# A change to a kernel

A Trainium2 kernel in raw Bass. Each change is traced through the code before it is run; then its result is given, and at the end why.

## The inputs

The reference program's inputs, by name, type and shape:

~~~text
L0_attn_emb: float32 [8, 512, 256]
L0_attn_W1: float32 [256, 256]
L0_attn_W2: float32 [256, 256]
L0_attn_W3: float32 [256, 256]
L0_attn_Wo: float32 [256, 256]
L0_ffn_gate_w: float32 [2, 256]
L0_ffn_w1: float32 [2, 256, 1024]
L0_ffn_b1: float32 [2, 1024]
L0_ffn_w2: float32 [2, 1024, 256]
L0_ffn_b2: float32 [2, 256]
L0_ffn_sw1: float32 [256, 1024]
L0_ffn_sb1: float32 [1024]
L0_ffn_sw2: float32 [1024, 256]
L0_ffn_sb2: float32 [256]
L1_attn_Wq: float32 [256, 1024]
L1_attn_Wk: float32 [256, 256]
L1_attn_Wv: float32 [256, 256]
L1_attn_Wo: float32 [1024, 256]
L1_ffn_w_gate: float32 [704, 256]
L1_ffn_w_up: float32 [704, 256]
L1_ffn_w_down: float32 [256, 704]
~~~

## The kernel

This version passes the check below. Parts that the changes do not touch are left out, as marked.

~~~python
import concourse.bass as bass
from concourse import mybir
from contextlib import ExitStack
F32 = mybir.dt.float32
F32R = mybir.dt.float32r
ALU = mybir.AluOpType
ACT = mybir.ActivationFunctionType
AX = mybir.AxisListType
UPTO = 6
P = 128
NBATCH, SEQ, D = 8, 512, 256
TT = SEQ // P
KD = D // P
HID = 1024
# ... lines 15 to 20 left out
INTER, BLK = 704, 16
RW = 88
CH = INTER // 2
KI = [(0, 128), (128, 128), (256, 128), (384, 128), (512, 96), (608, 96)]
XB, HB, WB = TT * D // BLK, INTER // BLK, INTER // RW * D // BLK
STEP = 2.0 ** 22
H1, KV1, D1 = 16, 4, 64
QT1 = SEQ // P
S1 = H1 * QT1
TL1 = 9
WQKV = (H1 + 2 * KV1) * D1
# ... lines 32 to 46 left out
class Layout:
    def __init__(self, arena, start, end):
        self.arena, self.at, self.end = arena, start, end
    def take(self, *dims):
        n = 1
        for d in dims:
            n *= d
        view = arena_view(self.arena, self.at, *dims)
        self.at += n
        assert self.at <= self.end, (self.at, self.end)
        return view
def macaron(nc, emb, l0, ffn0, l1, ffn1, tables, out):
    with ExitStack() as ctx:
# ... lines 60 to 62 left out
        ident = sb("ident", [P, P], F32)
# ... lines 64 to 72 left out
        R_ELEMS, F_ELEMS = 32128, 12416
        rounded = sb("rounded", [P, R_ELEMS], F32R)
        plain = sb("plain", [P, F_ELEMS], F32)
        psum = ctx.enter_context(nc.psum_tensor("psum", [P, 8, 512], F32))
        common = {n: ctx.enter_context(nc.semaphore(n)) for n in ("consts", "x_in", "out")}
        LN_SEMS = "ln_stat ln_mv ln_var ln_rstd xn"
# ... lines 79 to 102 left out
        def matmul3(out_, w_hi, w_lo, v_hi, v_lo, start, stop):
            nc.tensor.matmul(out_, w_hi, v_hi, start=start, stop=False)
            nc.tensor.matmul(out_, w_hi, v_lo, start=False, stop=False)
            return nc.tensor.matmul(out_, w_lo, v_hi, start=False, stop=stop)
        class Routed:
            R = Layout(rounded, 0, R_ELEMS)
            F = Layout(plain, 0, F_ELEMS)
# ... lines 110 to 112 left out
            xT_hi, xT_lo = R.take(KD, SEQ), R.take(KD, SEQ)
            h_hi, h_lo = R.take(NH, SEQ), R.take(NH, SEQ)
            raw = F.take(2, KD * HID)
# ... lines 116 to 119 left out
            y_sb = F.take(KD, SEQ)
            h_ps = psum[:, 0:2, :]
            y_ps = psum[:, 2:4, :]
            xT_ps = psum[:, 4:6, :]
            yT_ps = psum[:, 6:8, :].rearrange("p a (t d) -> p (a t) d", d=D)
            SEMS = ("rows raw0 raw1 w_hi w_lo cols gate_d gate_hi gate_lo " + LN_SEMS +
# ... lines 126 to 149 left out
        def routed_scalar(act, S):
            R_ = Routed
            def xT_hi(b):
                act.wait_ge(S["xT_ps"], b + 1)
                act.wait_ge(S["h_ps"], STEPS * b)
                for k in range(KD):
                    nc.scalar.activation(R_.xT_hi[:, k, :], R_.xT_ps[:, k, :], ACT.Copy).then_inc(S["xT_hi"], 1)
# ... lines 157 to 160 left out
            def batch(b, final):
                for s in range(STEPS):
                    if s < 2 * HJ:
                        act.wait_ge(S["h_masked"], 2 * HJ * b + s + 1)
                        src = R_.h_masked[:, s % 2, :]
                    else:
                        act.wait_ge(S["h_ps"], STEPS * b + s + 1)
                        src = R_.h_ps[:, s % 2, :]
                    act.wait_ge(S["h_lo"], STEPS * b + max(s - 1, 0))
                    act.wait_ge(S["l2"], STEPS * b + max(s - NH + 1, 0))
                    nc.scalar.activation(R_.h_full[:, s % 2, :], src, ACT.Relu, bias=bias_t[:, s:s + 1])
                    nc.scalar.activation(R_.h_hi[:, s % NH, :], src, ACT.Relu,
                                         bias=bias_t[:, s:s + 1]).then_inc(S["h_hi"], 1)
                if not final:
                    xT_hi(b + 1)
                act.wait_ge(S["l2"], STEPS * (b + 1))
                act.wait_ge(S["yT_ps"], b)
                for k in range(KD):
                    nc.scalar.activation(R_.y_sb[:, k, :], R_.y_ps[:, k, :], ACT.Identity,
                                         bias=y_bias[:, k:k + 1], scale=0.5).then_inc(S["y_sb"], 1)
# ... lines 181 to 185 left out
            def batch(b):
                ln_gpsimd(pool, S, b)
# ... lines 188 to 190 left out
        def routed_vector(dve, S):
            R_ = Routed
# ... lines 193 to 213 left out
            def xT_lo(b):
                for k in range(KD):
                    dve.wait_ge(S["xT_hi"], KD * b + k + 1)
                    nc.vector.tensor_tensor(R_.xT_lo[:, k, :], R_.xT_ps[:, k, :], R_.xT_hi[:, k, :].bitcast(F32),
                                            ALU.subtract).then_inc(S["xT_lo"], 1)
            ln_vector(dve, S, 0, R_.xn, xn_free)
            xT_lo(0)
            def batch(b, final):
                dve.wait_ge(S["gate_ps"], b + 1)
                nc.vector.tensor_scalar(R_.mask[:, 0, :], R_.xT_ps[:, 0, :], 0.0, None, ALU.is_le)
                nc.vector.tensor_scalar(R_.mask[:, 1, :], R_.xT_ps[:, 0, :], 0.0, None,
                                        ALU.is_gt).then_inc(S["mask"], 1)
                dve.wait_ge(S["mask"], b + 1)
                for s in range(STEPS + 1):
                    if s < 2 * HJ:
                        dve.wait_ge(S["h_ps"], STEPS * b + s + 1)
                        nc.vector.tensor_tensor(R_.h_masked[:, s % 2, :], R_.h_ps[:, s % 2, :],
                                                R_.mask[:, s // HJ, :], ALU.mult).then_inc(S["h_masked"], 1)
                    if s >= 1:
                        q, n = (s - 1) % 2, (s - 1) % NH
                        dve.wait_ge(S["h_hi"], STEPS * b + s)
                        nc.vector.tensor_tensor(R_.h_lo[:, n, :], R_.h_full[:, q, :],
                                                R_.h_hi[:, n, :].bitcast(F32), ALU.subtract).then_inc(S["h_lo"], 1)
                    if s == 4 and not final:
                        ln_vector(dve, S, b + 1, R_.xn, xn_free)
                if not final:
                    xT_lo(b + 1)
                dve.wait_ge(S["yT_ps"], b + 1)
                for h in range(2):
                    xs = x[:, bass.ds(b * TT + 2 * h, 2), :]
                    nc.vector.tensor_tensor(xs, xs, R_.yT_ps[:, 2 * h:2 * h + 2, :],
                                            ALU.add).then_inc(S["x_new"], 1)
# ... lines 246 to 249 left out
        def routed_tensor(pe, S):
            R_ = Routed
            pe.wait_ge(S["rows"], 5 * 16)
            nc.tensor.transpose(psum[:, 0, 0:34], R_.rows[0:34, :], ident[0:34, 0:34]).then_inc(S["cols"], 1)
            def transpose_x(b):
                pe.wait_ge(S["xn"], b + 1)
                pe.wait_ge(S["mask"], b)
                for k in range(KD):
                    for t in range(TT):
                        last = nc.tensor.transpose(R_.xT_ps[:, k, t * P:(t + 1) * P],
                                                   R_.xn[:, t, k * P:(k + 1) * P], ident[:, :])
                last.then_inc(S["xT_ps"], 1)
# ... lines 262 to 264 left out
            def layer1(b, s):
# ... lines 266 to 272 left out
                for k in range(KD):
                    cols = slice(j * P, (j + 1) * P)
# ... lines 275 to 277 left out
            def layer2(b, s):
                e, j = s // HJ, s % HJ
                pe.wait_ge(S["h_lo"], STEPS * b + s + 1)
                for k in range(KD):
                    cols = slice(k * P, (k + 1) * P)
# ... lines 283 to 285 left out
            def batch(b, final):
                pe.wait_ge(S["xT_lo"], KD * (b + 1))
                for k in range(KD):
                    last = matmul3(R_.xT_ps[:, 0, :], R_.gate_hi[:, k, :], R_.gate_lo[:, k, :],
                                   R_.xT_hi[:, k, :], R_.xT_lo[:, k, :], k == 0, k == KD - 1)
                last.then_inc(S["gate_ps"], 1)
                for s in range(STEPS + LAG):
                    if s < STEPS:
                        layer1(b, s)
                    if s >= LAG:
                        layer2(b, s - LAG)
                    if s == 12 and not final:
                        transpose_x(b + 1)
                pe.wait_ge(S["y_sb"], KD * (b + 1))
                pe.wait_ge(S["x_new"], 2 * b)
                for t in range(TT):
                    for k in range(KD):
                        last = nc.tensor.transpose(R_.yT_ps[:, t, k * P:(k + 1) * P],
                                                   R_.y_sb[:, k, t * P:(t + 1) * P], ident[:, :])
                last.then_inc(S["yT_ps"], 1)
# ... lines 306 to 309 left out
        class Attn0:
            R = Layout(rounded, 0, R_ELEMS)
            F = Layout(plain, 0, F_ELEMS)
# ... lines 313 to 315 left out
            xT_hi, xT_lo = R.take(KD, SEQ), R.take(KD, SEQ)
# ... lines 317 to 321 left out
            pT_hi, pT_lo = R.take(QT0, SEQ), R.take(QT0, SEQ)
            on_hi, on_lo = R.take(QT0, D), R.take(QT0, D)
            prob = F.take(2, QT0, SEQ)
            xn = F.take(TT, D)
            roped = F.take(TT, 2 * D)
            by_cos, by_sin = F.take(2 * D), F.take(2 * D)
            cos, sin = F.take(2 * D), F.take(2 * D)
# ... lines 329 to 331 left out
            raw = prob[:, 0].rearrange("p a (t d) -> p a t d", d=D)
# ... lines 333 to 337 left out
            pT_ps = psum[:, 4:6, :]
# ... lines 339 to 342 left out
            SEMS = ("raw tables sel zero w_ps w_hi w_lo pick " + LN_SEMS + " xT_ps xT_hi xT_lo qk_ps qk_sb rope_t roped"
                    " v_ps v_hi v_lo flat_ps flat_hi flat_lo stack_ps stack_act stack_dve s_ps neg_max prob pT_ps"
                    " pT_hi pT_lo av o_sb oT_ps o_red r_sum on on_hi on_lo mix_ps x_new")
            MOMENTS, NORMALISE, X_T, PROJECT = 1, 4, (7, 10), (13, 17, 21, 25)
# ... lines 347 to 352 left out
        def attn0_gpsimd(pool, S):
# ... lines 354 to 357 left out
            def early(b):
                ln_gpsimd(pool, S, b)
                sin = A.sin.rearrange("p (n a) -> p n a", a=2)
                by_sin = A.by_sin.rearrange("p (n a) -> p n a", a=2)
# ... lines 362 to 371 left out
                    nc.gpsimd.tensor_tensor(qk, A.by_cos, A.by_sin, ALU.add).then_inc(S["roped"], 1)
# ... lines 373 to 375 left out
        def attn0_scalar(act, S):
# ... lines 377 to 385 left out
            def xT_hi(b, k):
                act.wait_ge(S["xT_ps"], KD * b + k + 1)
                act.wait_ge(S["v_ps"], TT * b)
                nc.scalar.activation(A.xT_hi[:, k, :], A.early_ps, ACT.Copy).then_inc(S["xT_hi"], 1)
# ... lines 390 to 397 left out
            def batch(b, first, final):
# ... lines 399 to 411 left out
                for n in range(0, NSTACK0, 2):
                    act.wait_ge(S["stack_ps"], NSTACK0 * b + n + 1)
                    dst, src = stack_move(n)
# ... lines 415 to 448 left out
        def v_moves(v, ps, t):
            for hp in range(2):
                for c2 in range(2):
                    src = ps[64 * hp:64 * hp + 64, t, :].rearrange("p (a c d) -> p c a d", c=2, d=D0)[:, c2]
# ... lines 453 to 457 left out
        def attn0_vector(dve, S):
# ... lines 459 to 461 left out
            for e in range(2):
                for j in range(QT0):
                    for half in range(2):
                        for c2 in range(2):
                            src = A.raw[:, 3, e, :].rearrange("p (t c) -> p c t", c=8)[:, 2 * j + c2]
                            at = 64 * c2 + 32 * half
# ... lines 468 to 488 left out
            def xT_lo(b, k):
                dve.wait_ge(S["xT_hi"], KD * b + k + 1)
                nc.vector.tensor_tensor(A.xT_lo[:, k, :], A.early_ps, A.xT_hi[:, k, :].bitcast(F32),
                                        ALU.subtract).then_inc(S["xT_lo"], 1)
# ... lines 493 to 562 left out
        def attn0_tensor(pe, S):
# ... lines 564 to 579 left out
            def transpose_x(b, k):
                if k == 0:
                    pe.wait_ge(S["xn"], b + 1)
                pe.wait_ge(S["xT_lo"], KD * b + k)
                for t in range(TT):
                    last = nc.tensor.transpose(A.early_ps[:, t * P:(t + 1) * P], A.xn[:, t, k * P:(k + 1) * P],
                                               ident[:, :])
                last.then_inc(S["xT_ps"], 1)
            def project(ps, w_hi, w_lo, t):
                cols = slice(t * P, (t + 1) * P)
                for k in range(KD):
                    last = matmul3(ps, A.xT_hi[:, k, cols], A.xT_lo[:, k, cols], w_hi[:, k, :], w_lo[:, k, :],
                                   k == 0, k == KD - 1)
                return last
# ... lines 594 to 597 left out
            def mix(b):
                pe.wait_ge(S["on_lo"], b + 1)
                for e in range(2):
                    for half in range(2):
                        for j in range(QT0):
                            cols = slice(e * P, (e + 1) * P)
# ... lines 604 to 685 left out
        class Fp4:
            R = Layout(rounded, 0, R_ELEMS)
            F = Layout(plain, 0, F_ELEMS)
            wg_hi, wg_lo = R.take(KD, 2 * INTER), R.take(KD, 2 * INTER)
            wd_hi, wd_lo = R.take(len(KI), D), R.take(len(KI), D)
            xT_hi, xT_lo = R.take(TT, KD, P), R.take(TT, KD, P)
# ... lines 692 to 712 left out
            xT_ps = psum[:, 7, 0:KD * P]
            SEMS = ("raw wq w_abs wv w_ps w_hi w_lo " + LN_SEMS + " xq x_abs xv xT_ps xT_hi xT_lo g_ps u_ps silu"
# ... lines 715 to 718 left out
        def quantise_scale(dve, sem, n, v, amax, scale, inv, back):
# ... lines 720 to 727 left out
            nc.vector.scalar_tensor_tensor(blocks(v), blocks(v), (1.0 - 2.0 ** -22) / STEP, wide, ALU.mult,
                                           ALU.mult).then_inc(sem, 1)
        def quantise_round(dve, sem, n, v, size):
            nc.vector.scalar_tensor_tensor(v, size, 1.5, v, ALU.max, ALU.add).then_inc(sem, 1)
            dve.wait_ge(sem, n + 5)
            nc.vector.scalar_tensor_tensor(v, size, 1.5, v, ALU.max, ALU.subtract).then_inc(sem, 1)
# ... lines 734 to 736 left out
        def fp4_weights():
            F_ = Fp4
            flat = (lambda v: v.rearrange("p a b -> p (a b)"))
            return [flat(F_.raw_g)[0:RW], flat(F_.raw_u)[0:RW], F_.raw_d[:, 0, :], F_.raw_d[:, 1, :]]
        def fp4_sync(sp, S):
            F_ = Fp4
            wg, wu, wd = ffn1
            sp.dma_start(F_.raw_g[0:RW], wg.rearrange("(t p) d -> p t d", p=RW)).then_inc(S["raw"], 16)
            sp.dma_start(F_.raw_u[0:RW], wu.rearrange("(t p) d -> p t d", p=RW)).then_inc(S["raw"], 16)
            sp.dma_start(F_.raw_d, wd.rearrange("(t p) n -> p t n", p=P)).then_inc(S["raw"], 16)
        def fp4_scalar(act, S):
            F_ = Fp4
# ... lines 749 to 752 left out
            for n in range(8):
                act.wait_ge(S["w_ps"], n + 1)
                nc.scalar.activation(fp4_wg(F_.wg_hi, n), psum[:, n, 0:CH], ACT.Copy).then_inc(S["w_hi"], 1)
            for n in range(3):
                act.wait_ge(S["w_ps"], 9 + n)
                k = KI[2 * n][1]
                nc.scalar.activation(F_.wd_hi[0:k, 2 * n:2 * n + 2, :],
                                     psum[0:k, n, :].rearrange("p (a d) -> p a d", d=D), ACT.Copy).then_inc(S["w_hi"], 1)
# ... lines 761 to 763 left out
            def xT_hi(g, slot):
                act.wait_ge(S["xT_ps"], g + 1)
                nc.scalar.activation(F_.xT_hi[:, slot], F_.xT_ps.rearrange("p (k n) -> p k n", k=KD),
                                     ACT.Copy).then_inc(S["xT_hi"], 1)
# ... lines 768 to 772 left out
            def step(b, t, first, final):
# ... lines 774 to 777 left out
                if not (first and t < 2):
                    act.wait_ge(S["mult"], g - 1)
# ... lines 780 to 799 left out
        def fp4_wg(w, n):
            matrix, k, half = n // 4, n // 2 % 2, n % 2
            at = matrix * INTER + half * CH
            return w[:, k, at:at + CH]
        def fp4_gpsimd(pool, S):
            F_ = Fp4
            def xv(g, slot, early=False):
                if not early:
                    pool.wait_ge(S["xT_ps"], g - 1)
# ... lines 809 to 823 left out
        def fp4_vector(dve, S):
            F_ = Fp4
            dve.wait_ge(S["raw"], 3 * 16)
# ... lines 827 to 836 left out
            for n in range(8):
                dve.wait_ge(S["w_hi"], n + 1)
                nc.vector.tensor_tensor(fp4_wg(F_.wg_lo, n), psum[:, n, 0:CH], fp4_wg(F_.wg_hi, n).bitcast(F32),
                                        ALU.subtract).then_inc(S["w_lo"], 1)
            for n in range(3):
                dve.wait_ge(S["w_hi"], 9 + n)
                k = KI[2 * n][1]
                nc.vector.tensor_tensor(F_.wd_lo[0:k, 2 * n:2 * n + 2, :],
                                        psum[0:k, n, :].rearrange("p (a d) -> p a d", d=D),
                                        F_.wd_hi[0:k, 2 * n:2 * n + 2, :].bitcast(F32),
                                        ALU.subtract).then_inc(S["w_lo"], 1)
# ... lines 848 to 854 left out
            def xT_lo(g, slot):
                dve.wait_ge(S["xT_hi"], g + 1)
                nc.vector.tensor_tensor(F_.xT_lo[:, slot], F_.xT_ps.rearrange("p (k n) -> p k n", k=KD),
                                        F_.xT_hi[:, slot].bitcast(F32), ALU.subtract).then_inc(S["xT_lo"], 1)
            def hT_lo(g, q):
# ... lines 860 to 862 left out
                nc.vector.tensor_tensor(F_.hT_lo[0:96, q, 4 * P:6 * P], F_.hT_ps[0:96, 4 * P:6 * P],
                                        F_.hT_hi[0:96, q, 4 * P:6 * P].bitcast(F32),
                                        ALU.subtract).then_inc(S["hT_lo"], 1)
            def add_y(g):
                dve.wait_ge(S["y_ps"], g + 1)
                xs = x[:, g, :]
                nc.vector.scalar_tensor_tensor(xs, F_.y_ps, 0.5, xs, ALU.mult, ALU.add).then_inc(S["x_new"], 1)
            def step(b, t, first, final):
# ... lines 871 to 877 left out
                nc.vector.tensor_tensor(F_.h[:, q, :].rearrange("p (a n) -> p a n", a=2),
                                        F_.silu[:, q, :].rearrange("p (a n) -> p a n", a=2), F_.g_ps[:, 2:4, :],
                                        ALU.mult).then_inc(S["mult"], 1)
                dve.wait_ge(S["mult"], g + 1)
# ... lines 882 to 909 left out
        def fp4_tensor(pe, S):
            F_ = Fp4
            for n in range(8):
                matrix, k, half = n // 4, n // 2 % 2, n % 2
                pe.wait_ge(S["wv"], matrix + 1)
                raw = (F_.raw_g, F_.raw_u)[matrix]
# ... lines 916 to 920 left out
            for n in range(3):
                pe.wait_ge(S["w_lo"], n + 1)
                for i in range(2):
                    at, k = KI[2 * n + i]
# ... lines 925 to 928 left out
            pe.wait_ge(S["w_lo"], 11)
            def transpose_x(g, slot):
                pe.wait_ge(S["xv"], g + 1)
                pe.wait_ge(S["xT_lo"], g)
                for k in range(KD):
                    last = nc.tensor.transpose(F_.xT_ps[:, k * P:(k + 1) * P], F_.xv[:, slot % 2, k * P:(k + 1) * P],
                                               ident[:, :])
                last.then_inc(S["xT_ps"], 1)
            def gate_up(g, slot):
                pe.wait_ge(S["xT_lo"], g + 1)
                for c in range(4):
                    if c == 0:
                        pe.wait_ge(S["silu"], g)
                    if c == 2:
                        pe.wait_ge(S["mult"], g)
                    cols = slice(c * CH, (c + 1) * CH)
                    for k in range(KD):
                        last = matmul3(F_.g_ps[:, c, :], F_.xT_hi[:, slot, k, :], F_.xT_lo[:, slot, k, :],
                                       F_.wg_hi[:, k, cols], F_.wg_lo[:, k, cols], k == 0, k == KD - 1)
# ... lines 948 to 950 left out
            def transpose_h(g, q):
                pe.wait_ge(S["hv"], g + 1)
                pe.wait_ge(S["hT_lo"], g)
                for i, (at, k) in enumerate(KI):
                    last = nc.tensor.transpose(F_.hT_ps[0:k, i * P:(i + 1) * P], F_.hv[:, q, at:at + k], ident[:, :])
                last.then_inc(S["hT_ps"], 1)
            def down(g, q):
                pe.wait_ge(S["hT_lo"], g + 1)
                pe.wait_ge(S["x_new"], g)
                for i, (at, k) in enumerate(KI):
                    cols = slice(i * P, (i + 1) * P)
                    last = matmul3(F_.y_ps, F_.hT_hi[0:k, q, cols], F_.hT_lo[0:k, q, cols],
                                   F_.wd_hi[0:k, i, :], F_.wd_lo[0:k, i, :], i == 0, i == len(KI) - 1)
                last.then_inc(S["y_ps"], 1)
            def step(b, t, first, final):
                g = TT * b + t
                gate_up(g, t)
                if not (first and t == 0):
                    transpose_h(g - 1, (t + 1) % 2)
                if not (first and t < 2):
                    down(g - 2, t % 2)
                if not (final and t >= 2):
                    transpose_x(g + 2, (t + 2) % TT)
            transpose_x(0, 0)
            transpose_x(1, 1)
            for t in range(TT):
                step(0, t, True, False)
            with pe.Fori(1, NBATCH - 1) as b:
                for t in range(TT):
                    step(b, t, False, False)
            for t in range(TT):
                step(NBATCH - 1, t, False, True)
            end = TT * NBATCH
            transpose_h(end - 1, 1)
            down(end - 2, 0)
            down(end - 1, 1)
        class Attn1:
            R = Layout(rounded, 0, R_ELEMS)
            F = Layout(plain, 0, F_ELEMS)
            w_hi, w_lo = R.take(KD, WQKV), R.take(KD, WQKV)
            wo_hi, wo_lo = R.take(H1, D), R.take(H1, D)
            q = R.take(H1, SEQ)
            k_hi, k_lo = R.take(KV1, SEQ), R.take(KV1, SEQ)
            v = R.take(TT, KV1, 2 * D1)
# ... lines 995 to 1024 stand in the diff
            for dst, w in ((A.raw[:, :, 0:D], wk), (A.raw[:, :, D:2 * D], wv), (A.raw[:, :, 2 * D:], wq)):
                sp.dma_start(dst, w.rearrange("(k p) n -> p k n", p=P)).then_inc(S["raw"], 16)
            for half in range(2):
                sp.dma_start(A.raw_o[D1 * half:D1 * (half + 1)],
                             wo.rearrange("(h p) n -> p h n", p=D1)).then_inc(S["raw_o"], 16)
            sp.dma_start(A.cos, tables[2]).then_inc(S["tables"], 16)
# ... lines 1031 to 1037 stand in the diff
                        ln_gpsimd(pool, S, b + 1)
                    pool.wait_ge(S["r_sum"], H1 * b + h + 1)
                    for j in range(QT1):
                        pr = A.prob[:, h % 3, j, :]
# ... lines 1042 to 1047 stand in the diff
            batch(NBATCH - 1, True)
        def attn1_scalar(act, S):
            A = Attn1
            act.wait_ge(S["raw"], 3 * 16)
# ... lines 1052 to 1065 stand in the diff
                    ps = psum[:, n % 8, :]
                    if n < KV1:
                        nc.scalar.activation(A.k_hi[:, n, :], ps, ACT.Copy).then_inc(S["flat_hi"], 1)
                    else:
# ... lines 1070 to 1075 stand in the diff
                        h, i = divmod(e, QT1)
                        at = QT1 * (h % 3) + i
                        act.wait_ge(S["neg_max"], S1 * b + e + 1)
                        if i == 0:
                            act.wait_ge(S["pT_ps"], S1 * b + max(e - 2 * QT1, 0))
                        nc.scalar.activation(A.prob[:, h % 3, i, :], A.s_ps[:, e % 2, :], ACT.Exp,
                                             bias=A.neg_max[:, at:at + 1],
                                             accum_out=A.row_sum[:, at:at + 1]).then_inc(S["prob"], 1)
                    if 0 <= t < S1:
                        act.wait_ge(S["pT_ps"], S1 * b + t + 1)
                        act.wait_ge(S["av"], S1 * b + max(t - 1, 0))
# ... lines 1087 to 1092 stand in the diff
                        nc.scalar.activation(A.o_hi, A.o_ps[:, h % 2, :], ACT.Copy).then_inc(S["o_hi"], 1)
# ... lines 1094 to 1102 stand in the diff
            nc.vector.tensor_tensor(A.w_lo, A.raw, A.w_hi.bitcast(F32), ALU.subtract).then_inc(S["w_lo"], 1)
            dve.wait_ge(S["w_hi"], 2)
            nc.vector.tensor_tensor(A.wo_lo, A.raw_o, A.wo_hi.bitcast(F32), ALU.subtract).then_inc(S["w_lo"], 1)
            dve.wait_ge(S["tables"], 2 * 16)
# ... lines 1107 to 1147 stand in the diff
                    if n < KV1:
                        nc.vector.tensor_tensor(A.k_lo[:, n, :], ps, A.k_hi[:, n, :].bitcast(F32),
                                                ALU.subtract).then_inc(S["flat_lo"], 1)
                    else:
                        h = 2 * (n - KV1)
                        nc.vector.tensor_tensor(A.q[D1:2 * D1, h, :], ps[0:D1], A.q[0:D1, h, :].bitcast(F32),
                                                ALU.subtract)
# ... lines 1155 to 1160 stand in the diff
                        at = g % (3 * QT1)
                        dve.wait_ge(S["s_ps"], S1 * b + g + 1)
                        nc.vector.tensor_reduce(A.neg_max[:, at:at + 1], A.s_ps[:, g % 2, :], AX.X, ALU.max,
                                                negate=True).then_inc(S["neg_max"], 1)
                    if 0 <= t < S1:
                        dve.wait_ge(S["pT_hi"], S1 * b + t + 1)
                        nc.vector.tensor_tensor(A.pT_lo[:, t % 2, :], A.pT_ps[:, t % 2, :],
                                                A.pT_hi[:, t % 2, :].bitcast(F32),
                                                ALU.subtract).then_inc(S["pT_lo"], 1)
                    h, i = divmod(g - 1, QT1)
                    if i == QT1 - 1 and 0 <= h < H1:
                        at = slice(QT1 * (h % 3), QT1 * (h % 3 + 1))
                        dve.wait_ge(S["prob"], S1 * b + QT1 * (h + 1))
                        nc.vector.reciprocal(A.r_sum[:, at], A.row_sum[:, at]).then_inc(S["r_sum"], 1)
                    if g == 10 and not final:
# ... lines 1176 to 1190 stand in the diff
            batch(NBATCH - 1, True)
# ... lines 1192 to 1229 stand in the diff
                        h, i = divmod(g, QT1)
                        pe.wait_ge(S["prob"], S1 * b + max(g - 1, 0))
                        for m, part in enumerate((A.k_hi, A.k_lo)):
                            last = nc.tensor.matmul(A.s_ps[:, g % 2, :], A.q[:, h, i * P:(i + 1) * P],
                                                    part[:, h // (H1 // KV1), :], start=m == 0, stop=m == 1)
                        last.then_inc(S["s_ps"], 1)
                    if 0 <= t < S1:
                        h, i = divmod(t, QT1)
                        pe.wait_ge(S["norm"], S1 * b + QT1 * (h + 1))
                        pe.wait_ge(S["pT_lo"], S1 * b + max(t - 1, 0))
                        for j in range(QT1):
                            last = nc.tensor.transpose(A.pT_ps[:, t % 2, j * P:(j + 1) * P],
                                                       A.prob[:, h % 3, j, i * P:(i + 1) * P], ident[:, :])
                        last.then_inc(S["pT_ps"], 1)
                    if 0 <= a < S1:
                        h, i = divmod(a, QT1)
                        if i == 0:
                            pe.wait_ge(S["o_lo"], H1 * b + max(h - 1, 0))
                        pe.wait_ge(S["pT_lo"], S1 * b + a + 1)
                        for m, part in enumerate((A.pT_hi, A.pT_lo)):
                            last = nc.tensor.matmul(A.o_ps[:, h % 2, :], A.v[:, i, h // (H1 // KV1), :],
# ... lines 1251 to 1256 stand in the diff
                            pe.wait_ge(S["o_lo"], H1 * b + h + 1)
                            cols = slice(k * P, (k + 1) * P)
                            last = matmul3(A.y_ps[:, k, :], A.wo_hi[:, h, cols], A.wo_lo[:, h, cols], A.o_hi,
# ... lines 1260 to 1274 stand in the diff
                sp.dma_start(x[:, :, :], emb.rearrange("b (t p) d -> p (b t) d", p=P)).then_inc(common["x_in"], 16)
                sp.wait_ge(common["x_in"], 16)
            @block.gpsimd
            def _(pool):
                nc.gpsimd.memset(half_neg[:, :], -0.5).then_inc(common["consts"], 1)
                nc.gpsimd.memset(ident[:, :], 0.0).then_inc(common["consts"], 1)
                pool.wait_ge(common["consts"], 2)
                nc.gpsimd.affine_select(out=ident[:, :], in_=ident[:, :], compare_op=ALU.not_equal, fill=1.0,
                                        base=0, pattern=[[-1, P]], channel_multiplier=1).then_inc(common["consts"], 1)
                pool.wait_ge(common["consts"], 3)
        def run_stage(name, names, sync, gpsimd, scalar, vector, tensor):
            S = {n: nc.alloc_semaphore(f"{name}_{n}") for n in names.split()}
            with nc.Block() as block:
                @block.sync
                def _(sp):
                    sync(sp, S)
                @block.gpsimd
                def _(pool):
                    gpsimd(pool, S)
                @block.scalar
                def _(act):
                    scalar(act, S)
                @block.vector
                def _(dve):
                    vector(dve, S)
                @block.tensor
                def _(pe):
                    tensor(pe, S)
            nc.clear_and_free_semaphores(list(S.values()))
            nc.all_engine_barrier()
        routed = (Routed.SEMS, routed_sync, routed_gpsimd, routed_scalar, routed_vector, routed_tensor)
        attn0 = (Attn0.SEMS, attn0_sync, attn0_gpsimd, attn0_scalar, attn0_vector, attn0_tensor)
        fp4 = (Fp4.SEMS, fp4_sync, fp4_gpsimd, fp4_scalar, fp4_vector, fp4_tensor)
        attn1 = (Attn1.SEMS, attn1_sync, attn1_gpsimd, attn1_scalar, attn1_vector, attn1_tensor)
        for n, (name, stage) in enumerate((("ffn_a", routed), ("attn_b", attn0), ("ffn_c", routed), ("ffn_d", fp4),
# ... lines 1310 to 1320 left out
def rope_tables():
# ... lines 1322 to 1325 left out
    cos = np.repeat(np.cos(angle), 2, axis=-1).reshape(P, D)
    sin = np.stack((-np.sin(angle), np.sin(angle)), axis=-1).reshape(P, D)
    scale = H0 ** -0.5
    inv1 = (1.0 / np.float32(10000.0) ** (np.arange(0, D1, 2, dtype=np.float32) / np.float32(D1))).astype(np.float32)
# ... lines 1330 to 1333 left out
    both = (lambda a: np.stack((a * D1 ** -0.5, a), 2).astype(np.float32))
# ... lines 1335 to 1355 left out
~~~

## The check

Each version is built for the chip and then run in the instruction-level simulator with its race detector on. The run must end, and the outputs must be finite and agree with the reference within bounds. A version can fail by a data race, a semaphore race, a deadlock, NaN or inf, wrong values, a read of memory that it has not written, or a refusal by the build. The simulator fills memory that was never written with NaN and refuses most reads of bytes that still belong to an earlier tile.

## Change 1, to the kernel above

~~~diff
--- before.py
+++ after.py
@@ -995,30 +995,34 @@
             o_hi, o_lo = R.take(SEQ), R.take(SEQ)
             pT = R.take(2, 2, SEQ)
             pT_hi, pT_lo = pT[:, 0], pT[:, 1]
-            xT = pT.rearrange("p a b c -> p (a b c)").rearrange("p (a b c) -> p a b c", a=2, b=KD)
-            xT_hi, xT_lo = xT[:, 0], xT[:, 1]
+            xT_hi, xT_lo = q[:, 0:KD, :], q[:, KD:2 * KD, :]
             xn = F.take(TT, D)
             cos = F.take(TT, 2, D1 // 2)
             sin = F.take(TT, 2, D1)
             row_sum, r_sum, neg_max = F.take(3 * QT1), F.take(3 * QT1), F.take(3 * QT1)
             prob_at = F.at
             prob = F.take(3, QT1, SEQ)
-            by_cos, by_sin = F.take(D + D1 * H1), F.take(D + D1 * H1)
-            y_sb = by_cos[:, 0:KD * SEQ].rearrange("p (k n) -> p k n", k=KD)
-            G = Layout(plain, prob_at, F_ELEMS)
-            roped = G.take(TT, 2 * D + D1 * H1)
+            by_sin = F.take(2, D1 * (H1 + KV1))
+            k_cos = F.take(2, D)
+            y_sb = F.take(KD, SEQ)
+            TILE = 2 * D + D1 * H1
+            T = Layout(plain, prob_at, F_ELEMS)
+            tiles = T.take(TT, TILE)
+            roped = (tiles[:, 2], tiles[:, 3], tiles[:, 0], tiles[:, 1])
             G = Layout(plain, prob_at, F_ELEMS)
             raw = G.take(KD, WQKV)
             raw_o = G.take(H1, D)
             xT_ps = psum[:, 0:2, :]
             s_ps, pT_ps, o_ps, y_ps = psum[:, 0:2, :], psum[:, 2:4, :], psum[:, 4:6, :], psum[:, 6:8, :]
-            yT_ps = psum[:, 2:4, :].rearrange("p a (t d) -> p (a t) d", d=D)
-            SEMS = ("raw raw_o tables w_hi w_lo " + LN_SEMS + " xT_ps xT_hi xT_lo kv_ps q_ps roped rope_v rope_q v_hi v_lo"
+            yT_ps = psum[:, 6:8, :].rearrange("p a (t d) -> p (a t) d", d=D)
+            X_T, PROJECT_Q = S1 + 1, S1 + 4
+            SEMS = ("raw raw_o tables w_hi w_lo " + LN_SEMS + " xT_ps xT_hi xT_lo kv_ps q_ps roped rope_q rope_k v_hi v_lo"
                     " flat_ps flat_hi flat_lo s_ps neg_max prob r_sum norm pT_ps pT_hi pT_lo av o_hi o_lo out_h"
                     " y_sb yT_ps x_new")
-        def attn1_qkv_ps(t):
-            at = 2 if t % 2 == 0 else 5
-            return psum[:, at, :], psum[:, at + 1:at + 3, :].rearrange("p a n -> p (a n)")
+        def attn1_q_ps(t):
+            return psum[:, t % 2 * 2:t % 2 * 2 + 2, :].rearrange("p a n -> p (a n)")
+        def attn1_kv_ps(t):
+            return psum[:, 4 + t % 2, :]
         def attn1_sync(sp, S):
             A = Attn1
             wq, wk, wv, wo = l1
@@ -1031,7 +1035,20 @@
             sp.dma_start(A.sin, tables[3]).then_inc(S["tables"], 16)
         def attn1_gpsimd(pool, S):
             A = Attn1
+            def rope_sum(b):
+                for t in range(TT):
+                    q = A.roped[t][:, 2 * D:]
+                    pool.wait_ge(S["rope_q"], TT * b + t + 1)
+                    nc.gpsimd.tensor_tensor(q, q, A.by_sin[:, t % 2, 0:H1 * D1], ALU.add)
+                    pool.wait_ge(S["rope_k"], TT * b + t + 1)
+                    kd = A.roped[t][:, 0:2 * D].rearrange("p (h a d) -> p h a d", a=2, d=D1)
+                    for a in range(2):
+                        last = nc.gpsimd.tensor_tensor(
+                            kd[:, :, a, :], A.k_cos[:, t % 2, :].rearrange("p (h d) -> p h d", d=D1),
+                            A.by_sin[:, t % 2, H1 * D1:].rearrange("p (h d) -> p h d", d=D1), ALU.add)
+                    last.then_inc(S["roped"], 1)
             ln_gpsimd(pool, S, 0)
+            rope_sum(0)
             def batch(b, final):
                 for h in range(H1):
                     if h == 2 and not final:
@@ -1042,6 +1059,8 @@
                         at = QT1 * (h % 3) + j
                         nc.gpsimd.tensor_tensor(pr, pr, A.r_sum[:, at:at + 1].to_broadcast([P, SEQ]),
                                                 ALU.mult).then_inc(S["norm"], 1)
+                if not final:
+                    rope_sum(b + 1)
             batch(0, False)
             with pool.Fori(1, NBATCH - 1) as b:
                 batch(b, False)
@@ -1052,14 +1071,16 @@
             nc.scalar.activation(A.w_hi, A.raw, ACT.Copy).then_inc(S["w_hi"], 1)
             act.wait_ge(S["raw_o"], 2 * 16)
             nc.scalar.activation(A.wo_hi, A.raw_o, ACT.Copy).then_inc(S["w_hi"], 1)
-            def batch(b):
+            def xT_hi(b):
                 act.wait_ge(S["xT_ps"], b + 1)
                 for k in range(KD):
                     nc.scalar.activation(A.xT_hi[:, k, :], A.xT_ps[:, k, :], ACT.Copy).then_inc(S["xT_hi"], 1)
+            def split_qkv(b):
+                act.wait_ge(S["av"], S1 * b)
                 for t in range(TT):
                     act.wait_ge(S["kv_ps"], TT * b + t + 1)
                     nc.scalar.activation(A.v[:, t, :, 0:D1],
-                                         attn1_qkv_ps(t)[0][:, D:2 * D].rearrange("p (h d) -> p h d", d=D1),
+                                         attn1_kv_ps(t)[:, D:2 * D].rearrange("p (h d) -> p h d", d=D1),
                                          ACT.Copy).then_inc(S["v_hi"], 1)
                 for n in range(FLAT1):
                     act.wait_ge(S["flat_ps"], FLAT1 * b + n + 1)
@@ -1070,6 +1091,9 @@
                         h = 2 * (n - KV1)
                         nc.scalar.activation(A.q[0:D1, h, :], ps[0:D1], ACT.Copy)
                         nc.scalar.activation(A.q[0:D1, h + 1, :], ps[D1:2 * D1], ACT.Copy).then_inc(S["flat_hi"], 1)
+            xT_hi(0)
+            split_qkv(0)
+            def batch(b, final):
                 for g in range(S1 + TL1 + 3):
                     e, t = g - 1, g - TL1 - 1
                     if 0 <= e < S1:
@@ -1087,6 +1111,8 @@
                         nc.scalar.activation(A.pT_hi[:, t % 2, :], A.pT_ps[:, t % 2, :],
                                              ACT.Copy).then_inc(S["pT_hi"], 1)
                     h, i = divmod(t - 2, QT1)
+                    if g == A.X_T + 1 and not final:
+                        xT_hi(b + 1)
                     if i == QT1 - 1 and h >= 0:
                         act.wait_ge(S["av"], S1 * b + QT1 * (h + 1))
                         act.wait_ge(S["out_h"], H1 * b + h)
@@ -1094,9 +1120,12 @@
                 act.wait_ge(S["out_h"], H1 * (b + 1))
                 for k in range(KD):
                     nc.scalar.activation(A.y_sb[:, k, :], A.y_ps[:, k, :], ACT.Copy).then_inc(S["y_sb"], 1)
-            batch(0)
-            with act.Fori(1, NBATCH) as b:
-                batch(b)
+                if not final:
+                    split_qkv(b + 1)
+            batch(0, False)
+            with act.Fori(1, NBATCH - 1) as b:
+                batch(b, False)
+            batch(NBATCH - 1, True)
         def attn1_vector(dve, S):
             A = Attn1
             dve.wait_ge(S["w_hi"], 1)
@@ -1107,41 +1136,38 @@
             def xn_free(eng, b):
                 eng.wait_ge(S["xT_ps"], b)
             ln_vector(dve, S, 0, A.xn, xn_free)
-            def rope(b, t):
-                kv_ps, q_ps = attn1_qkv_ps(t)
-                own = 2 * (TT * b + t)
-                dve.wait_ge(S["q_ps"], TT * b + t + 1)
-                dve.wait_ge(S["roped"], TT * b + t)
-                for n, (src, heads, at) in enumerate(((q_ps, H1, 0), (kv_ps[:, 0:D], KV1, H1 * D1))):
-                    size = heads * D1
-                    cos = A.cos[:, t, n, :].unsqueeze(1).to_broadcast([P, 2 * heads, D1 // 2])
-                    nc.vector.tensor_tensor(A.by_cos[:, at:at + size].rearrange("p (h i) -> p h i", i=D1 // 2),
-                                            src.rearrange("p (h i) -> p h i", i=D1 // 2), cos, ALU.mult)
-                    halves = src.rearrange("p (h a i) -> p h a i", a=2, i=D1 // 2)
-                    by_sin = A.by_sin[:, at:at + size].rearrange("p (h a i) -> p h a i", a=2, i=D1 // 2)
-                    for a in range(2):
-                        sin = A.sin[:, t, n, a * D1 // 2:(a + 1) * D1 // 2].unsqueeze(1).to_broadcast(
-                            [P, heads, D1 // 2])
-                        last = nc.vector.tensor_tensor(by_sin[:, :, a, :], halves[:, :, 1 - a, :], sin, ALU.mult)
-                    last.then_inc(S["rope_v"], 1)
-                dve.wait_ge(S["rope_v"], own + 2)
-                kd = A.roped[:, t, 0:2 * D].rearrange("p (h a d) -> p h a d", a=2, d=D1)
-                k3 = (lambda v: v[:, H1 * D1:].rearrange("p (h d) -> p h d", d=D1))
-                for a in range(2):
-                    nc.vector.tensor_tensor(kd[:, :, a, :], k3(A.by_cos), k3(A.by_sin), ALU.add)
-                nc.vector.tensor_tensor(A.roped[:, t, 2 * D:], A.by_cos[:, 0:H1 * D1], A.by_sin[:, 0:H1 * D1],
-                                        ALU.add).then_inc(S["roped"], 1)
-            def batch(b, final):
+            def xT_lo(b):
                 for k in range(KD):
                     dve.wait_ge(S["xT_hi"], KD * b + k + 1)
                     nc.vector.tensor_tensor(A.xT_lo[:, k, :], A.xT_ps[:, k, :], A.xT_hi[:, k, :].bitcast(F32),
                                             ALU.subtract).then_inc(S["xT_lo"], 1)
-                for t in range(TT):
-                    dve.wait_ge(S["v_hi"], TT * b + t + 1)
-                    nc.vector.tensor_tensor(A.v[:, t, :, D1:2 * D1],
-                                            attn1_qkv_ps(t)[0][:, D:2 * D].rearrange("p (h d) -> p h d", d=D1),
-                                            A.v[:, t, :, 0:D1].bitcast(F32), ALU.subtract).then_inc(S["v_lo"], 1)
-                    rope(b, t)
+            def rotate(t, n, heads, src, by_cos, by_sin):
+                cos = A.cos[:, t, n, :].unsqueeze(1).to_broadcast([P, 2 * heads, D1 // 2])
+                nc.vector.tensor_tensor(by_cos.rearrange("p (h i) -> p h i", i=D1 // 2),
+                                        src.rearrange("p (h i) -> p h i", i=D1 // 2), cos, ALU.mult)
+                halves = src.rearrange("p (h a i) -> p h a i", a=2, i=D1 // 2)
+                by_sin = by_sin.rearrange("p (h a i) -> p h a i", a=2, i=D1 // 2)
+                for a in range(2):
+                    sin = A.sin[:, t, n, a * D1 // 2:(a + 1) * D1 // 2].unsqueeze(1).to_broadcast([P, heads, D1 // 2])
+                    last = nc.vector.tensor_tensor(by_sin[:, :, a, :], halves[:, :, 1 - a, :], sin, ALU.mult)
+                return last
+            def rotate_q(b, t, first=False):
+                if not first:
+                    dve.wait_ge(S["pT_ps"], S1 * b - (QT1 if t < 2 else 0))
+                if t >= 2:
+                    dve.wait_ge(S["roped"], TT * b + t - 1)
+                dve.wait_ge(S["q_ps"], TT * b + t + 1)
+                rotate(t, 0, H1, attn1_q_ps(t), A.roped[t][:, 2 * D:],
+                       A.by_sin[:, t % 2, 0:H1 * D1]).then_inc(S["rope_q"], 1)
+            def rotate_k(b, t):
+                dve.wait_ge(S["kv_ps"], TT * b + t + 1)
+                rotate(t, 1, KV1, attn1_kv_ps(t)[:, 0:D], A.k_cos[:, t % 2, :],
+                       A.by_sin[:, t % 2, H1 * D1:]).then_inc(S["rope_k"], 1)
+                dve.wait_ge(S["v_hi"], TT * b + t + 1)
+                nc.vector.tensor_tensor(A.v[:, t, :, D1:2 * D1],
+                                        attn1_kv_ps(t)[:, D:2 * D].rearrange("p (h d) -> p h d", d=D1),
+                                        A.v[:, t, :, 0:D1].bitcast(F32), ALU.subtract).then_inc(S["v_lo"], 1)
+            def split_qk(b):
                 for n in range(FLAT1):
                     dve.wait_ge(S["flat_hi"], FLAT1 * b + n + 1)
                     ps = psum[:, n % 8, :]
@@ -1155,6 +1181,12 @@
                         nc.vector.tensor_tensor(A.q[D1:2 * D1, h + 1, :], ps[D1:2 * D1],
                                                 A.q[0:D1, h + 1, :].bitcast(F32),
                                                 ALU.subtract).then_inc(S["flat_lo"], 1)
+            xT_lo(0)
+            for t in range(TT):
+                rotate_q(0, t, first=True)
+                rotate_k(0, t)
+            split_qk(0)
+            def batch(b, final):
                 for g in range(S1 + TL1 + 3):
                     t = g - TL1 - 1
                     if g < S1:
@@ -1176,15 +1208,28 @@
                         ln_moments(dve, S, b + 1)
                     if g == 14 and not final:
                         ln_normalise(dve, S, b + 1, A.xn, xn_free)
+                    if g == A.X_T + 1 and not final:
+                        xT_lo(b + 1)
+                    if g == A.PROJECT_Q + 1 and not final:
+                        rotate_q(b + 1, 0)
                     h, i = divmod(t - 2, QT1)
                     if i == QT1 - 1 and h >= 0:
                         dve.wait_ge(S["o_hi"], H1 * b + h + 1)
                         nc.vector.tensor_tensor(A.o_lo, A.o_ps[:, h % 2, :], A.o_hi.bitcast(F32),
                                                 ALU.subtract).then_inc(S["o_lo"], 1)
+                if not final:
+                    rotate_k(b + 1, 0)
+                    rotate_q(b + 1, 1)
+                    rotate_k(b + 1, 1)
                 dve.wait_ge(S["yT_ps"], b + 1)
                 for h in range(2):
                     xs = x[:, bass.ds(b * TT + 2 * h, 2), :]
                     nc.vector.tensor_tensor(xs, xs, A.yT_ps[:, 2 * h:2 * h + 2, :], ALU.add).then_inc(S["x_new"], 1)
+                if not final:
+                    for t in range(2, TT):
+                        rotate_q(b + 1, t)
+                        rotate_k(b + 1, t)
+                    split_qk(b + 1)
             batch(0, False)
             with dve.Fori(1, NBATCH - 1) as b:
                 batch(b, False)
@@ -1192,38 +1237,55 @@
         def attn1_tensor(pe, S):
             A = Attn1
             pe.wait_ge(S["w_lo"], 2)
-            def batch(b):
+            def transpose_x(b):
                 pe.wait_ge(S["xn"], b + 1)
+                pe.wait_ge(S["prob"], S1 * b)
                 for k in range(KD):
                     for t in range(TT):
                         last = nc.tensor.transpose(A.xT_ps[:, k, t * P:(t + 1) * P],
                                                    A.xn[:, t, k * P:(k + 1) * P], ident[:, :])
                 last.then_inc(S["xT_ps"], 1)
-                pe.wait_ge(S["xT_lo"], KD * (b + 1))
+            def project(ps, t, at):
+                cols = slice(t * P, (t + 1) * P)
+                for k in range(KD):
+                    last = matmul3(ps, A.xT_hi[:, k, cols], A.xT_lo[:, k, cols], A.w_hi[:, k, at:at + SEQ],
+                                   A.w_lo[:, k, at:at + SEQ], k == 0, k == KD - 1)
+                return last
+            def project_q(b, t):
+                if t == 0:
+                    pe.wait_ge(S["xT_lo"], KD * (b + 1))
+                elif t == 1:
+                    pe.wait_ge(S["pT_lo"], S1 * b)
+                else:
+                    pe.wait_ge(S["rope_q"], TT * b + t - 1)
+                for c in range(2):
+                    last = project(attn1_q_ps(t)[:, c * SEQ:(c + 1) * SEQ], t, (c + 1) * SEQ)
+                last.then_inc(S["q_ps"], 1)
+            def project_kv(b, t):
+                if t < 2:
+                    pe.wait_ge(S["o_lo"], H1 * b)
+                else:
+                    pe.wait_ge(S["rope_k"], TT * b + t - 1)
+                    pe.wait_ge(S["v_lo"], TT * b + t - 1)
+                project(attn1_kv_ps(t), t, 0).then_inc(S["kv_ps"], 1)
+            def transpose_qk(b):
+                pe.wait_ge(S["roped"], TT * (b + 1))
+                pe.wait_ge(S["v_lo"], TT * (b + 1))
                 pe.wait_ge(S["x_new"], 2 * b)
-                for t in range(TT):
-                    kv_ps, q_ps = attn1_qkv_ps(t)
-                    if t >= 2:
-                        pe.wait_ge(S["roped"], TT * b + t - 1)
-                        pe.wait_ge(S["v_lo"], TT * b + t - 1)
-                    cols = slice(t * P, (t + 1) * P)
-                    for c, ps in enumerate((kv_ps, q_ps[:, 0:SEQ], q_ps[:, SEQ:2 * SEQ])):
-                        for k in range(KD):
-                            wc = slice(c * SEQ, (c + 1) * SEQ)
-                            last = matmul3(ps, A.xT_hi[:, k, cols], A.xT_lo[:, k, cols], A.w_hi[:, k, wc],
-                                           A.w_lo[:, k, wc], k == 0, k == KD - 1)
-                        if c == 0:
-                            last.then_inc(S["kv_ps"], 1)
-                    last.then_inc(S["q_ps"], 1)
-                pe.wait_ge(S["roped"], TT * (b + 1))
                 for n in range(FLAT1):
                     if n >= 8:
                         pe.wait_ge(S["flat_lo"], FLAT1 * b + n - 7)
                     for t in range(TT):
                         last = nc.tensor.transpose(psum[:, n % 8, t * P:(t + 1) * P],
-                                                   A.roped[:, t, n * P:(n + 1) * P], ident[:, :])
+                                                   A.roped[t][:, n * P:(n + 1) * P], ident[:, :])
                     last.then_inc(S["flat_ps"], 1)
                 pe.wait_ge(S["flat_lo"], FLAT1 * (b + 1))
+            transpose_x(0)
+            for t in range(TT):
+                project_q(0, t)
+                project_kv(0, t)
+            transpose_qk(0)
+            def batch(b, final):
                 for g in range(S1 + TL1 + 6):
                     t, a = g - TL1, g - TL1 - 2
                     if g < S1:
@@ -1251,6 +1313,13 @@
                                                     part[:, a % 2, :], start=i == 0 and m == 0,
                                                     stop=i == QT1 - 1 and m == 1)
                         last.then_inc(S["av"], 1)
+                    if not final:
+                        if g == A.X_T:
+                            transpose_x(b + 1)
+                        if g == A.PROJECT_Q:
+                            project_q(b + 1, 0)
+                        if g == S1 + TL1 + 2:
+                            project_q(b + 1, 1)
                     for k in range(KD):
                         h, i = divmod(a - 2 - k, QT1)
                         if i == QT1 - 1 and 0 <= h < H1:
@@ -1260,15 +1329,24 @@
                                            A.o_lo, h == 0, h == H1 - 1)
                             if k == KD - 1:
                                 last.then_inc(S["out_h"], 1)
+                if not final:
+                    project_kv(b + 1, 0)
+                    project_kv(b + 1, 1)
                 pe.wait_ge(S["y_sb"], KD * (b + 1))
                 for t in range(TT):
                     for k in range(KD):
                         last = nc.tensor.transpose(A.yT_ps[:, t, k * P:(k + 1) * P],
                                                    A.y_sb[:, k, t * P:(t + 1) * P], ident[:, :])
                 last.then_inc(S["yT_ps"], 1)
-            batch(0)
-            with pe.Fori(1, NBATCH) as b:
-                batch(b)
+                if not final:
+                    for t in range(2, TT):
+                        project_q(b + 1, t)
+                        project_kv(b + 1, t)
+                    transpose_qk(b + 1)
+            batch(0, False)
+            with pe.Fori(1, NBATCH - 1) as b:
+                batch(b, False)
+            batch(NBATCH - 1, True)
         with nc.Block() as block:
             @block.sync
             def _(sp):
~~~

### Trace

1. Hunks in order.
 - Class body: `xT_hi, xT_lo` move into `q` heads 0 to 3. `by_sin`, `k_cos` and `y_sb` get their own space. `roped` becomes four tiles over `prob`. `yT_ps` moves to banks 6 and 7. `q_ps` uses banks 0-1 or 2-3, kv bank 4 or 5. Semaphore `rope_v` goes, `rope_k` comes.
 - GpSimd: `rope_sum` does the rope additions and increments `roped`.
 - ACT: `xT_hi(b+1)` at g 66; `split_qkv(b+1)` after `y_sb`; last batch peeled.
 - DVE: `xT_lo` at g 66, `rotate_q(b+1, 0)` at g 69, the other rotations after the loop.
 - PE: `transpose_x` at g 65, `project_q` at g 68 and g 75, kv and the remainder after the loop; last batch peeled.

2. Space in `plain` (12416 elements). xn 1024, cos 256 and sin 512 make 1792; three 12-element vectors put `prob_at` at 1828. prob 6144 reaches 7972, by_sin 2560 reaches 10532, k_cos 512 reaches 11044, y_sb 1024 reaches 12068. It fits. Four tiles of 1536 are 6144, exactly `prob`. The raw weights end at 1828 + 3072 + 4096 = 8996, inside by_sin. DVE reads `raw_o` for `wo_lo` before its first rotation, which waits for `q_ps`, issued behind PE's `w_lo` wait for 2; its `w_hi` wait for 2 covers ACT's reads. Closed.

3. Does a tile overwrite live probabilities? Slots h%3 occupy 0-2048, 2048-4096 and 4096-6144. `roped[0]` is tile 2 (3072-4608) and `roped[1]` is tile 3 (4608-6144), so they touch heads 13 and 14. The wait is `S1 * b - (QT1 if t < 2 else 0)`, called with b+1: for b = 0 that is 60, all transposes through head 14. Head 15 lies in slot 0, outside both tiles. t = 2 and 3 use tiles 0 and 1 and wait for 64. Each transpose had waited on `norm`, so GpSimd's in-place writes and ACT's Exp writes precede too. GpSimd's writes to the k part follow `rope_q` and `rope_k`, which carry the same wait. In the opposite direction, the next Exp waits on `neg_max`, behind score matmuls issued after all `roped` transposes. Closed.

4. Are xT values written into `q` while scores still read it? The last score is g 63. `transpose_x` is at g 65 and increments `xT_ps` on its last transpose; the Trainium skill's TensorE page says matmuls start and end in program order, so all score reads are over before ACT writes. DVE follows `xT_hi`. Later, ACT rewrites heads 0 to 3 only after `flat_ps`, and those transposes are issued after all four projections. Closed.

5. PSUM banks 0 and 1. `transpose_x` waits `prob` for 64(b+1), so ACT's Exp has finished with `s_ps`; each Exp had waited on DVE's maximum. `project_q(b+1, 0)` waits for all `xT_lo`, hence both readers of `xT_ps`. t = 2 waits `rope_q` for 4(b+1)+1, the reader of t = 0. Banks 2 and 3: `project_q(b+1, 1)` waits all 64 `pT_lo`; t = 3 waits `rope_q` +2. Closed.

6. Banks 4 and 5: `project_kv` for t < 2 waits `o_lo` for 16(b+1), which follows `o_hi`. t = 2, 3 wait both `rope_k` and `v_lo`, covering rotation, v high and v low. Banks 6 and 7: yT transposes wait both `y_sb` increments, the only reads of `y_ps`. `transpose_qk` waits `x_new` for 2(b+1) before flats 6 and 7, and `roped` and `v_lo` before flats 0 to 5. The next `y_ps` matmul follows the complete `flat_lo` wait. No bank has an unordered reader.

7. Could the staggered waits deadlock? PE g 65 needs prob 64, made by ACT at g 64, whose pT copy 54 needs PE g 63. ACT g 66 needs pT 57 and `xT_ps`, both from PE g 65, and av 55, where a = 54 at PE g 65 gives exactly 55. DVE g 66 needs ACT g 66. PE g 68 needs DVE g 66 for `xT_lo`, and pT_lo 58 from DVE g 67. DVE g 69 waits pT_ps 60 (t = 59, PE g 68) and q_ps from PE g 68. PE g 75 needs pT_lo 64 from DVE g 73. ACT and DVE g 75 need av 64 from PE g 74 and out_h 15 from PE g 73. Everything points backward.

8. Tail. PE issues kv 0 and 1, then waits `y_sb`. ACT makes `y_sb` after out_h 16 (PE g 77), then splits v. DVE `rotate_k(b+1, 0)` needs kv_ps and v_hi, both obtainable, then rotates q 1 and k 1, then takes yT. PE's q 2 needs only the g 69 rotation; kv 2 needs k 0. `rotate_q(2)` needs roped +1 from GpSimd, whose inputs are done by then. The prologue runs the same steps, on PE with q and kv of each t in turn, with zero thresholds for earlier batches and `first=True`, which skips the negative threshold. Counts per batch: kv_ps 4, q_ps 4, rope_q 4, rope_k 4, roped 4, flat 12. No cycle.

9. by_sin and k_cos have two slots by t%2. `rotate_q(t)` for t ≥ 2 waits roped t-1 in the batch, so t-2 has been consumed; `rotate_k` follows on the same queue. Across batches, flat transposes waited for all `roped`. The `roped` increment sits on the third GpSimd operation: does it cover the earlier two? The Trainium skill's GPSIMD page says each core takes instructions in turn and completion needs all eight cores; every core's earlier share is then done. The three operations read nothing that another core wrote. Closed.

10. Operands. GpSimd touches SBUF only: q is [P,1024], k views are [P,4,64] on both sides. The cosine broadcast is [P,32,32] for q and [P,8,32] for k. Tile width 1536 gives 12 flats, with k duplicated first as the flats expect. `v` is rewritten after av 64(b+1); DVE's low half follows v_hi. `xn` is reused only after `xT_ps`. `y_sb` for b follows out_h, behind the earlier yT reads on PE. All legal.

11. The riskiest access is the early rotation into tile 2 while head 15 is still unfinished; the pT_ps wait for 60 and head 15's place in slot 0 close it. No fault was found in the printed lines, so the forecast is a pass, with remaining doubt in the long cross-engine chains.

Verdict before the run: it passes the check (chance of passing: 87 in 100).

### Result

The version failed with a data race.

~~~text
PsumBankConflict: PSUM bank conflict (core 0): Activation READ(psum) and the earlier DVE READ(psum) both use PSUM bank 4, partitions 0-31, and nothing orders them: the earlier instruction is DVE instruction #2660 and engine Activation is only synchronized with DVE instructions through #2654.
Prior Instruction I-12037 : DVE TensorTensor out=[dt.float32@plain_set+9028:[[12416, 128], [64, 4], [1, 32]]] in=[dt.float32@psum_set+2048:[[4096, 128], [64, 4], [1, 32]], dt.float32@plain_set+1376:[[12416, 128], [0, 4], [1, 32]]] op=AluOpType.mult  update:S[attn_e_rope_k]++1
Current Instruction I-10500 : ACT Activation wait:S[attn_e_kv_ps]>=1 out=[dt.float32r@rounded_set+26624:[[32128, 128], [128, 4], [1, 64]]] in=[dt.float32@psum_set+2304:[[4096, 128], [1, 256]], 0, 1, 0] func=ActivationFunctionType.Copy  update:S[attn_e_v_hi]++1
~~~

## Trying a fix

The message pairs two reads of PSUM bank 4. The earlier is DVE #2660: output offset 9028 is `by_sin` at 7972 plus 1024 plus 32, the second sine product of `rotate_k(0, 0)`. The current one is ACT's copy from offset 2304, the v columns in `split_qkv`, released by `kv_ps` >= 1. Both engines wait only for the projection. The removed loop waited for `v_hi` before the v subtraction and then called `rope`; the new `rotate_k` puts its `rotate` call before that wait. Disjoint columns do not help: the Trainium skill's PSUM page counts read against read on one bank and quadrant as a collision. While the two reads share a bank and quadrant, the repair must order the pair. DVE already needs `v_hi`, so moving that wait up covers every tile without another semaphore.

~~~diff
--- before.py
+++ after.py
@@ -1162,7 +1162,7 @@
             def rotate_k(b, t):
                 dve.wait_ge(S["kv_ps"], TT * b + t + 1)
+                dve.wait_ge(S["v_hi"], TT * b + t + 1)
                 rotate(t, 1, KV1, attn1_kv_ps(t)[:, 0:D], A.k_cos[:, t % 2, :],
                        A.by_sin[:, t % 2, H1 * D1:]).then_inc(S["rope_k"], 1)
-                dve.wait_ge(S["v_hi"], TT * b + t + 1)
                 nc.vector.tensor_tensor(A.v[:, t, :, D1:2 * D1],
                                         attn1_kv_ps(t)[:, D:2 * D].rearrange("p (h d) -> p h d", d=D1),
~~~

Every DVE read of a kv bank now follows ACT's read of the same tile, and the next write of that bank still waits for `v_lo` and for `rope_k` or `roped`. The new risk is a cycle, but ACT's v copy needs only `kv_ps`, `av` and its own earlier work, none of which waits for this rotation. Counts and space stay unchanged. A second fault hidden behind this first report, perhaps in the left-out lines or the GpSimd chain, is the remaining doubt. Chance of passing: 88 in 100.

The patched version passed the check.

The pass confirms that ordering DVE's K rotation behind ACT's V copy cures the conflict; the patched version was not run on a chip. It gives up the overlap of those two, and `rotate_k(b + 1, 0)` now also follows `y_sb`. A `rope_k` wait before ACT's copy could order them instead.

## Why change 1 failed

The deciding rule is the one cited from the PSUM page above: two engines may not access one bank and quadrant at once, reads against reads and disjoint columns included. Before the change, DVE's `v_hi` wait and V subtraction stood ahead of `rope(b, t)`, so every DVE read of the kv bank followed ACT's copy.

A chip would be harmed where the reads overlap in time: that page reports `PSUM_COLLISION`, status 1004 and wrong data for colliding readers, ScalarE against VectorE reads among them. This kernel on a chip: not run.

The trace in hindsight. Step 6 went wrong. It says "No bank has an unordered reader", having checked, for banks 4 and 5, only that the next writers wait: `project_kv` for `o_lo` or for `rope_k` and `v_lo`, and `transpose_qk` for `roped` and `v_lo`. It assumed two readers need no order between them. Listing the waits in front of each reader of bank 4 would have shown both engines released by `kv_ps`, with DVE's `v_hi` wait standing after `rotate`. Step 1 listed the new functions without noting that the change had swapped this order.

Step 8 traced the same waits, but only for deadlock. Step 11 ranked SBUF reuse as the riskiest access and so missed a fault met in the first batch.

To carry over. When a change reorders consumers of one PSUM bank, list the wait before every reader on each engine: ScalarE and VectorE reads of one bank and quadrant need an order between them, even on disjoint columns.
